# A change to a kernel

A Trainium2 kernel in raw Bass. Each change is traced through the code before it is run; then its result is given, and at the end why.

## The inputs

From the reference program:

~~~python
kernel_name = 'mk_vit_tower_d1_tok_img1024_r4_af52ec'
~~~

The reference program's inputs, by name, type and shape:

~~~text
x: float32 [16, 3, 96, 96]
L0_tok_W: float32 [256, 768]
L0_tok_b: float32 [256]
L0_tok_cls_token: float32 [1, 1, 256]
L0_tok_pos_embed: float32 [1, 37, 256]
L0_attn_W_Q: float32 [16, 64, 256]
L0_attn_W_K: float32 [16, 64, 256]
L0_attn_W_V: float32 [16, 64, 256]
L0_attn_W_O: float32 [16, 256, 64]
L0_attn_b_Q: float32 [16, 64]
L0_attn_b_K: float32 [16, 64]
L0_attn_b_V: float32 [16, 64]
L0_attn_b_O: float32 [256]
L0_ffn_W1: float32 [1024, 256]
L0_ffn_b1: float32 [1024]
L0_ffn_W2: float32 [256, 1024]
L0_ffn_b2: float32 [256]
~~~

## The kernel

This version passes the check below.

~~~python
import concourse.bass as bass
from concourse import mybir
from contextlib import ExitStack
from itertools import zip_longest
F32 = mybir.dt.float32
F32R = mybir.dt.float32r
ALU = mybir.AluOpType
ACT = mybir.ActivationFunctionType
AX = mybir.AxisListType
IMAGES, SEQ, DIM = 16, 37, 256
TOKENS = IMAGES * SEQ
PATCH_DIM = 3 * 16 * 16
KP = PATCH_DIM // 128
KD = DIM // 128
HEADS, HEAD_DIM = 16, 64
PAIRS = HEADS // 2
FF = 1024
FT = FF // 128
TILES = [(t, min(128, TOKENS - t)) for t in range(0, TOKENS, 128)]
NT = len(TILES)
PER_GROUP = 128 // SEQ
GROUP = PER_GROUP * SEQ
GROUPS = [(g, min(GROUP, TOKENS - g)) for g in range(0, TOKENS, GROUP)]
NG = len(GROUPS)
UNITS = 2 * NG
UW = GROUP + 1
HALF = TOKENS // 2
ZHALF = [(0, 3 * GROUP), (3 * GROUP, TOKENS)]
FFN_CHUNKS = [(0, 256, 0, 2), (256, TOKENS, 2, NT)]
PASSES_AT = [(3, 2), (2, 2), (2, 2), (2, 2), (2, 2), (1, 2), (0, 0)]
VALUES_AT = 3
SPLIT_AT = (1, 2)
EARLY = 4
QUERIES_AT, KEYS_AT = (1, 3), (4, 5)
EPS = 1e-5
SCALE = float(HEAD_DIM) ** -0.5
HIDDEN_KEY = -1e5 / SCALE
OTHER_IMAGE = -1e30
def vit_block(nc, xw, wqk, wv, wo, w1, w2, bias_cols, bias_rows, tok_bias, cls, pos, out):
    with ExitStack() as ctx:
        def sb(name, shape, dt=F32):
            return ctx.enter_context(nc.sbuf_tensor(name, shape, dt))
        def overlay(*specs):
            def size(spec):
                n = 1
                for d in spec[1][1:]:
                    n *= d
                return n
            held = max(range(len(specs)), key=lambda i: size(specs[i]))
            tensors = {}
            for i, spec in enumerate(specs):
                if i != held:
                    with nc.sbuf_tensor(*spec) as tensors[i]:
                        pass
            tensors[held] = sb(*specs[held])
            return [tensors[i] for i in range(len(specs))]
        def sem(name):
            return ctx.enter_context(nc.semaphore(name))
        XW = [128, KP, TOKENS + DIM]
        xw_sb, attn = overlay(("xw_sb", XW, F32), ("attn", [128, 3 * UNITS * UW], F32))
        xw_hi, z_hi = overlay(("xw_hi", XW, F32R), ("z_hi", [128, PAIRS * TOKENS], F32R))
        xw_lo, V, h_lo = overlay(("xw_lo", XW, F32R), ("V", [128, NG, FF], F32), ("h_lo", [128, FT, TOKENS], F32R))
        wqk_sb, h_hi = overlay(("wqk_sb", [128, (PAIRS + 1) * KD * 256], F32), ("h_hi", [128, FT, TOKENS], F32R))
        wv_sb = sb("wv_sb", [128, KD, FF])
        wv_split, z_lo = overlay(("wv_split", [128, 2 * KD, FF], F32R), ("z_lo", [128, PAIRS * TOKENS], F32R))
        wv_hi, wv_lo = wv_split[:, 0:KD, :], wv_split[:, KD:2 * KD, :]
        wo_sb = sb("wo_sb", [128, PAIRS * DIM])
        w1_sb, wo_hi = overlay(("w1_sb", [128, KD * FF], F32), ("wo_hi", [128, PAIRS * DIM], F32R))
        w2_sb, wo_lo = overlay(("w2_sb", [128, FT * DIM], F32), ("wo_lo", [128, PAIRS * DIM], F32R))
        cols = sb("cols", [128, 4 * 8])
        rows = sb("rows", [128, 2 * DIM])
        pos_sb, xn = overlay(("pos_sb", [SEQ, DIM], F32), ("xn", [128, NT, DIM], F32))
        first_sb = sb("first_sb", [SEQ, DIM])
        ident = sb("ident", [128, 128])
        first_hi, first_lo = sb("first_hi", [SEQ, DIM], F32R), sb("first_lo", [SEQ, DIM], F32R)
        onehot, pt = overlay(("onehot", [SEQ, TOKENS], F32R), ("pt", [GROUP, 4 * UW], F32))
        mask = sb("mask", [GROUP, UW])
        ones = sb("ones", [128, 128])
        power = sb("power", [128, 1])
        wqk_hi = [sb(f"wqk_hi{n}", [128, KD * 256], F32R) for n in range(2)]
        wqk_lo = [sb(f"wqk_lo{n}", [128, KD * 256], F32R) for n in range(2)]
        w1q, w2q = sb("w1q", [128, KD * FF], F32R), sb("w2q", [128, FT * DIM], F32R)
        below = wv_sb[:, :, :].rearrange("p k n -> p (k n)")
        absum = sb("absum", [128, 2])
        gate = sb("gate", [128, 4])
        h0 = sb("h0", [128, NT, DIM])
        h1 = sb("h1", [128, NT, DIM])
        stat = sb("stat", [128, NT, 6])
        mv = sb("mv", [128, NT, 2])
        ve = sb("ve", [128, NT])
        rs0, rs1 = sb("rs0", [128, NT]), sb("rs1", [128, NT])
        rt0, rt1 = sb("rt0", [128, NT]), sb("rt1", [128, NT])
        XC = GROUP * NG
        xn_hi, xn_lo = sb("xn_hi", [128, KD, XC], F32R), sb("xn_lo", [128, KD, XC], F32R)
        V = V[0:GROUP, :, :]
        Vp = [sb(f"Vp{n}", [GROUP, NG, 128]) for n in range(2)]
        HR = max(b - a for a, b, _, _ in FFN_CHUNKS)
        qk, late = overlay(("qk", [128, 4 * TOKENS], F32), ("late", [128, 2 * HR + NT * DIM], F32))
        QT = [qk[:, n * TOKENS:(n + 1) * TOKENS] for n in (0, 1)]
        KT = [qk[:, n * TOKENS:(n + 1) * TOKENS] for n in (2, 3)]
        hr = [late[:, n * HR:(n + 1) * HR] for n in range(2)]
        y = late[:, 2 * HR:].rearrange("p (i n) -> p i n", n=DIM)
        by_unit = attn[0:GROUP, :].rearrange("p (a u c) -> p a u c", a=3, c=UW)
        P = [by_unit[:, 0], by_unit[:, 1]]
        SM = by_unit[:, 2]
        nmax = sb("nmax", [GROUP, UNITS])
        rsum = sb("rsum", [GROUP, UNITS])
        rinv = sb("rinv", [GROUP, UNITS])
        PT = [pt[:, n * 2 * UW:(n + 1) * 2 * UW].rearrange("p (h q) -> p h q", h=2) for n in range(2)]
        B = [ctx.enter_context(nc.psum_tensor(f"bank{n}", [128, 512], F32)) for n in range(8)]
        S_BANK, T_BANK, Z_BANK, J_BANK = B[0:2], B[2:4], B[4:6], B[6:8]
        XT_BANK = [B[6:8], [B[3], B[5]]]
        O_BANK = [B[6], B[7], B[0], B[1], B[2]]
        U_BANK = [B[4], B[6], B[7]]
        D_BANK = [B[0], B[1], B[2], B[3], B[5]]
        ld_xw = [sem(f"ld_xw{k}") for k in range(KP)]
        ld_small, ld_cols, ld_rows = sem("ld_small"), sem("ld_cols"), sem("ld_rows")
        ld_wqk, ld_wv, ld_wo, ld_w1, ld_w2 = (sem(f"ld_{n}") for n in ("wqk", "wv", "wo", "w1", "w2"))
        filled = sem("filled")
        consts_ready = sem("consts_ready")
        zeros_ready = sem("zeros_ready")
        add_ready = sem("add_ready")
        xwh_done, xw_ready = sem("xwh_done"), sem("xw_ready")
        fh_done, first_ready = sem("fh_done"), sem("first_ready")
        woh_done, wo_ready = sem("woh_done"), sem("wo_ready")
        emb_done = sem("emb_done")
        h_ready = sem("h_ready")
        stat_done, mv_done, ve_ready = sem("stat_done"), sem("mv_done"), sem("ve_ready")
        pow_done, nt_a, rstd_ready = sem("pow_done"), sem("nt_a"), sem("rstd_ready")
        xn_done = sem("xn_done")
        xt_done = sem("xt_done")
        xh_done, xn_ready = sem("xh_done"), sem("xn_ready")
        wvh_done, wv_ready = sem("wvh_done"), sem("wv_ready")
        wqh_done, wq_ready = sem("wqh_done"), sem("wq_ready")
        abs_done, total_done, gam_done, gate_done, gate_ready = (
            sem(n) for n in ("abs_done", "total_done", "gam_done", "gate_done", "gate_ready"))
        below_done, wff_ready = sem("below_done"), sem("wff_ready")
        v_done = sem("v_done")
        va_ready, vd_ready = sem("va_ready"), sem("vd_ready")
        vp_ready = sem("vp_ready")
        proj_done = sem("proj_done")
        q_ready, k_ready = sem("q_ready"), sem("k_ready")
        s_done, sm_ready, exp_done = sem("s_done"), sem("sm_ready"), sem("exp_done")
        inv_ready, p_ready = sem("inv_ready"), sem("p_ready")
        t_done = sem("t_done")
        pt_ready = [sem("pt_even_ready"), sem("pt_odd_ready")]
        z_done, z_ready = [sem("z0_done"), sem("z1_done")], [sem("z0_ready"), sem("z1_ready")]
        zh_done = [sem("zh0_done"), sem("zh1_done")]
        hb0_ready, hb1_ready = sem("hb0_ready"), sem("hb1_ready")
        o_done = sem("o_done")
        f1_done, relu_done, hh_done, ff_ready = sem("f1_done"), sem("relu_done"), sem("hh_done"), sem("ff_ready")
        f2_done, y_ready, stored = sem("f2_done"), sem("y_ready"), sem("stored")
        block = ctx.enter_context(nc.Block())
        def cols_of(group_units, j):
            return cols[:, bass.ds(group_units * 8 + j, 1)]
        def steps(eng, step):
            step(0, 0)
            with eng.Fori(0, PAIRS // 2 - 1) as twice:
                step(twice * 2 + 1, 1)
                step(twice * 2 + 2, 0)
            step(PAIRS - 1, 1)
            step(PAIRS, 0)
        def count(eng, value):
            if not isinstance(value, int):
                eng.lower_val(value)
            return value
        def has(j, lo, hi):
            return lo <= j < hi if isinstance(j, int) else True
        @block.sync
        def _(sp):
            for k in range(KP):
                sp.dma_start(xw_sb[:, k, :], xw[k]).then_inc(ld_xw[k], 16)
            sp.dma_start(pos_sb[:, :], pos).then_inc(ld_small, 16)
            sp.dma_start(first_sb[0:1, :], cls).then_inc(ld_small, 16)
            sp.dma_start(first_sb[1:SEQ, :], tok_bias.broadcast_to([SEQ - 1, DIM])).then_inc(ld_small, 16)
            sp.dma_start(wv_sb[:, :, :], wv).then_inc(ld_wv, 16)
            sp.dma_start(cols[:, :], bias_cols).then_inc(ld_cols, 16)
            sp.dma_start(rows[:, :], bias_rows.broadcast_to([128, 2 * DIM])).then_inc(ld_rows, 16)
            sp.dma_start(w1_sb[:, :], w1).then_inc(ld_w1, 16)
            sp.dma_start(w2_sb[:, :], w2).then_inc(ld_w2, 16)
            sp.dma_start(wqk_sb[:, 0:PAIRS * KD * 256], wqk).then_inc(ld_wqk, 16)
            sp.dma_start(wo_sb[:, :], wo).then_inc(ld_wo, 16)
            for i, (t, n) in enumerate(TILES):
                sp.wait_ge(y_ready, i + 1)
                sp.dma_start(out[t:t + n, :], y[0:n, i, :]).then_inc(stored, 16)
            sp.wait_ge(stored, 16 * NT)
        @block.gpsimd
        def _(pool):
            pool.memset(onehot[:, :].bitcast(F32), 0.0).then_inc(filled, 1)
            pool.memset(ident[:, :], 0.0).then_inc(filled, 1)
            pool.memset(mask[:, :], 0.0).then_inc(filled, 1)
            pool.memset(power[:, :], -0.5).then_inc(filled, 1)
            pool.wait_ge(filled, 4)
            pool.affine_select(out=onehot[:, :], in_=onehot[:, :].bitcast(F32), compare_op=ALU.not_equal, fill=1.0, base=0,
                               pattern=[[0, IMAGES], [-1, SEQ]], channel_multiplier=1).then_inc(consts_ready, 1)
            pool.affine_select(out=ident[:, :], in_=ident[:, :], compare_op=ALU.not_equal, fill=1.0, base=0,
                               pattern=[[-1, 128]], channel_multiplier=1).then_inc(consts_ready, 1)
            mk = mask[:, 0:GROUP]
            pool.affine_select(out=mk, in_=mk, compare_op=ALU.is_ge, fill=HIDDEN_KEY, base=0,
                               pattern=[[-1, GROUP]], channel_multiplier=1).then_inc(filled, 1)
            pool.wait_ge(filled, 5)
            pool.affine_select(out=mk, in_=mk, compare_op=ALU.is_ge, fill=OTHER_IMAGE, base=0,
                               pattern=[[-SEQ, PER_GROUP], [0, SEQ]], channel_multiplier=1).then_inc(filled, 1)
            pool.wait_ge(filled, 6)
            pool.affine_select(out=mk, in_=mk, compare_op=ALU.is_ge, fill=OTHER_IMAGE, base=SEQ - 1,
                               pattern=[[SEQ, PER_GROUP], [0, SEQ]], channel_multiplier=-1).then_inc(consts_ready, 1)
            def inverse_root(i, rs):
                pool.wait_ge(ve_ready, i + 1)
                t = i % NT
                n = TILES[t][1]
                pool.tensor_tensor(rs[0:n, t:t + 1], ve[0:n, t:t + 1], power[0:n, :], ALU.pow).then_inc(pow_done, 1)
            for i in range(NT):
                inverse_root(i, rs0)
            pool.wait_ge(ld_rows, 16)
            for i, (t, n) in enumerate(TILES):
                pool.wait_ge(h_ready, i + 1)
                pool.wait_ge(xn_done, i + 1)
                pool.tensor_tensor(h0[0:n, i, :], h0[0:n, i, :], rows[0:n, 0:DIM], ALU.add).then_inc(hb0_ready, 1)
            pool.wait_ge(wff_ready, 2)
            pool.wait_ge(woh_done, 1)
            pool.tensor_tensor(wo_lo[:, :], wo_sb[:, :], wo_hi[:, :].bitcast(F32),
                               ALU.subtract).then_inc(wo_ready, 1)
            def step(j, par):
                if has(j, 0, PAIRS):
                    if isinstance(j, int) and j == 0:
                        pool.wait_ge(va_ready, NG)
                        pool.wait_ge(vd_ready, NG)
                    if has(j, 2, PAIRS):
                        pool.wait_ge(z_ready[1], j)
                    pool.tensor_copy(Vp[par][:, :, :], V[:, :, bass.ds(j * 128, 128)]).then_inc(vp_ready, 1)
                    for half, units, n in ((0, slice(0, 6), GROUP), (1, slice(6, 10), GROUP), (1, slice(10, 12), SEQ)):
                        pool.wait_ge(inv_ready, 2 * j + half + 1)
                        pool.wait_ge(exp_done, 12 * j + units.stop)
                        p = P[par][0:n, units, 0:n]
                        pool.tensor_tensor(p, p, rinv[0:n, units].unsqueeze(2).broadcast_to(list(p.shape)),
                                           ALU.mult).then_inc(p_ready, 1)
            steps(pool, step)
            for i, (t, n) in enumerate(TILES):
                inverse_root(NT + i, rs1)
            for i, (t, n) in enumerate(TILES):
                pool.wait_ge(h_ready, NT + i + 1)
                pool.wait_ge(xn_done, NT + i + 1)
                pool.tensor_tensor(h1[0:n, i, :], h1[0:n, i, :], rows[0:n, DIM:2 * DIM], ALU.add).then_inc(hb1_ready, 1)
        def transposed_hi(act, i):
            t, n = TILES[i % NT]
            act.wait_ge(xt_done, i + 1)
            bank = XT_BANK[i // NT][i % 2]
            act.activation(xn_hi[:, :, t:t + n], bank[:, 0:2 * 128].rearrange("p (k t) -> p k t", k=2)[:, :, 0:n],
                           ACT.Copy, scale=-0.5).then_inc(xh_done, 1)
        def relus(act, c, f0, f1):
            t0, t1, _, _ = FFN_CHUNKS[c]
            for f in range(f0, f1):
                act.wait_ge(f1_done, c * FT + f + 1)
                if c * FT + f >= 2:
                    act.wait_ge(ff_ready, c * FT + f - 1)
                act.activation(hr[f % 2][:, 0:t1 - t0], U_BANK[(c * FT + f) % 3][:, 0:t1 - t0], ACT.Relu,
                               bias=cols[:, 24 + f:25 + f]).then_inc(relu_done, 1)
        @block.scalar
        def _(act):
            for k in range(KP):
                act.wait_ge(ld_xw[k], 16)
                act.activation(xw_hi[:, k, :], xw_sb[:, k, :], ACT.Copy).then_inc(xwh_done, 1)
            act.wait_ge(ld_wv, 16)
            for k in range(KD):
                act.activation(wv_hi[:, k, :], wv_sb[:, k, :], ACT.Copy).then_inc(wvh_done, 1)
            for i, (t, n) in enumerate(TILES):
                act.wait_ge(stat_done, i + 1)
                act.activation(h0[0:n, i, :], B[i][0:n, 0:DIM], ACT.Copy).then_inc(h_ready, 1)
                if i >= 2:
                    transposed_hi(act, i - 2)
            for m in range(2):
                act.wait_ge((ld_w1, ld_w2)[m], 16)
                if m:
                    act.wait_ge(abs_done, m)
                else:
                    act.wait_ge(wv_ready, KD)
                act.activation(below, (w1_sb, w2_sb)[m][:, :], ACT.Abs,
                               accum_out=absum[:, m:m + 1]).then_inc(abs_done, 1)
            def values_a(g):
                act.wait_ge(v_done, 2 * g + 1)
                act.activation(V[:, g, 0:512], B[(2 * g) % 4][0:GROUP, :], ACT.Copy).then_inc(va_ready, 1)
            for g in range(NG - 1):
                if g < 2:
                    transposed_hi(act, NT - 2 + g)
                values_a(g)
            def queries(j, par, c):
                n = count(act, 4 * j + c + 1)
                act.wait_ge(ld_cols, 16)
                act.wait_ge(proj_done, n)
                act.activation(QT[par][:, c * HALF:(c + 1) * HALF], J_BANK[c][:, 0:HALF], ACT.Identity,
                               bias=cols_of(0, j)).then_inc(q_ready, 1)
            queries(0, 0, 0)
            queries(0, 0, 1)
            act.wait_ge(wff_ready, 1)
            act.wait_ge(ld_wo, 16)
            act.activation(wo_hi[:, :], wo_sb[:, :], ACT.Copy).then_inc(woh_done, 1)
            def attended_hi(j, half):
                a, b = ZHALF[half]
                n = count(act, j + 1)
                act.wait_ge(ld_cols, 16)
                act.wait_ge(z_done[half], n)
                act.activation(z_hi[:, bass.ds(j * TOKENS + a, b - a)], Z_BANK[half][:, 0:b - a], ACT.Identity,
                               bias=cols_of(2, j)).then_inc(zh_done[half], 1)
            def step(j, par):
                for g, (t, n) in enumerate(GROUPS):
                    if has(j, 1, PAIRS + 1) and g % 2:
                        act.wait_ge(t_done, 6 * (j - 1) + g + 1)
                        act.activation(PT[1][0:n, :, 0:n],
                                       T_BANK[1][0:n, 0:2 * UW].rearrange("p (h q) -> p h q", h=2)[:, :, 0:n],
                                       ACT.Copy).then_inc(pt_ready[1], 1)
                    if g in QUERIES_AT and has(j, 0, PAIRS - 1):
                        queries(j + 1, 1 - par, QUERIES_AT.index(g))
                    if has(j, 0, PAIRS):
                        for h in range(2):
                            u = 2 * g + h
                            act.wait_ge(sm_ready, 12 * j + u + 1)
                            act.activation(P[par][0:n, u, 0:n], SM[0:n, u, 0:n], ACT.Exp, bias=nmax[0:n, u:u + 1],
                                           scale=-1.0, accum_out=rsum[0:n, u:u + 1]).then_inc(exp_done, 1)
                    if isinstance(j, int) and j == 0 and g == VALUES_AT:
                        values_a(NG - 1)
                    if g == 4 and has(j, 1, PAIRS + 1):
                        attended_hi(j - 1, 0)
                if has(j, 1, PAIRS + 1):
                    attended_hi(j - 1, 1)
            steps(act, step)
            for i in range(NT - 2):
                transposed_hi(act, NT + i)
            relus(act, 0, 0, FT // 2)
            transposed_hi(act, 2 * NT - 2)
            relus(act, 0, FT // 2, FT)
            transposed_hi(act, 2 * NT - 1)
            relus(act, 1, 0, FT)
        def hidden(dve, c, f0, f1):
            t0, t1, _, _ = FFN_CHUNKS[c]
            for f in range(f0, f1):
                n = c * FT + f + 1
                r = hr[f % 2][:, 0:t1 - t0]
                dve.wait_ge(relu_done, n)
                dve.tensor_copy(h_hi[:, f, t0:t1], r).then_inc(hh_done, 1)
                dve.wait_ge(hh_done, n)
                dve.tensor_tensor(h_lo[:, f, t0:t1], r, h_hi[:, f, t0:t1].bitcast(F32),
                                  ALU.subtract).then_inc(ff_ready, 1)
        @block.vector
        def _(dve):
            dve.memset(ones[:, :], 1.0).then_inc(zeros_ready, 1)
            dve.memset(wqk_sb[:, PAIRS * KD * 256:], 0.0).then_inc(zeros_ready, 1)
            for k in range(KD):
                dve.memset(xn_hi[:, k, TOKENS:].bitcast(F32), 0.0).then_inc(zeros_ready, 1)
                dve.memset(xn_lo[:, k, TOKENS:].bitcast(F32), 0.0).then_inc(zeros_ready, 1)
            dve.memset(rsum[:, :], 1.0).then_inc(zeros_ready, 1)
            for n, free in enumerate((*pt_ready, *z_ready)):
                dve.memset(rinv[:, n:n + 1], 1.0).then_inc(free, 1)
            for k in range(KP):
                dve.wait_ge(xwh_done, k + 1)
                dve.tensor_tensor(xw_lo[:, k, :], xw_sb[:, k, :], xw_hi[:, k, :].bitcast(F32),
                                  ALU.subtract).then_inc(xw_ready, 1)
            dve.wait_ge(ld_small, 48)
            dve.tensor_tensor(first_sb[:, :], first_sb[:, :], pos_sb[:, :], ALU.add).then_inc(add_ready, 1)
            dve.wait_ge(add_ready, 1)
            dve.tensor_copy(first_hi[:, :], first_sb[:, :]).then_inc(fh_done, 1)
            dve.wait_ge(fh_done, 1)
            dve.tensor_tensor(first_lo[:, :], first_sb[:, :], first_hi[:, :].bitcast(F32),
                              ALU.subtract).then_inc(first_ready, 1)
            for k in range(KD):
                dve.wait_ge(wvh_done, k + 1)
                dve.tensor_tensor(wv_lo[:, k, :], wv_sb[:, k, :], wv_hi[:, k, :].bitcast(F32),
                                  ALU.subtract).then_inc(wv_ready, 1)
            def variance(i, src):
                t = i % NT
                n = TILES[t][1]
                dve.wait_ge(emb_done if i < NT else h_ready, i + 1)
                dve.bn_stats(stat[0:n, t, :], src).then_inc(stat_done, 1)
                yield
                dve.wait_ge(stat_done, i + 1)
                dve.bn_aggr(mv[0:n, t, :], stat[0:n, t, :]).then_inc(mv_done, 1)
                yield
                dve.wait_ge(mv_done, i + 1)
                dve.tensor_scalar(ve[0:n, t:t + 1], mv[0:n, t, 1:2], EPS, None, ALU.add).then_inc(ve_ready, 1)
                yield
            def normalise(i, h, rs, rt):
                t = i % NT
                n = TILES[t][1]
                r, w, v = rs[0:n, t:t + 1], rt[0:n, t:t + 1], ve[0:n, t:t + 1]
                dve.wait_ge(pow_done, i + 1)
                dve.scalar_tensor_tensor(w, r, r, v, ALU.mult, ALU.mult).then_inc(nt_a, 1)
                yield
                dve.wait_ge(nt_a, i + 1)
                dve.scalar_tensor_tensor(w, w, -3.0, r, ALU.add, ALU.mult).then_inc(rstd_ready, 1)
                yield
                dve.wait_ge(rstd_ready, i + 1)
                if i < NT:
                    dve.wait_ge(h_ready, i + 1)
                else:
                    dve.wait_ge(xt_done, i - NT + 1)
                dve.tensor_scalar(xn[0:n, t, :], h[0:n, t, :], mv[0:n, t, 0:1], w,
                                  ALU.subtract, ALU.mult).then_inc(xn_done, 1)
                yield
            def together(*chains):
                for parts in zip_longest(*chains):
                    pass
            def transposed_lo(i):
                t, n = TILES[i % NT]
                dve.wait_ge(xh_done, i + 1)
                src = XT_BANK[i // NT][i % 2][:, 0:2 * 128].rearrange("p (k t) -> p k t", k=2)[:, :, 0:n]
                dve.scalar_tensor_tensor(xn_lo[:, :, t:t + n], src, -0.5, xn_hi[:, :, t:t + n].bitcast(F32),
                                         ALU.mult, ALU.subtract).then_inc(xn_ready, 1)
            def split_pair(j, par):
                src = wqk_sb[:, bass.ds(j * (KD * 256), KD * 256)]
                dve.tensor_copy(wqk_hi[par][:, :], src).then_inc(wqh_done, 1)
                yield
                dve.wait_ge(wqh_done, j + 1)
                dve.tensor_tensor(wqk_lo[par][:, :], src, wqk_hi[par][:, :].bitcast(F32),
                                  ALU.subtract).then_inc(wq_ready, 1)
                yield
            for i in range(NT + 1):
                together(*([variance(i, B[i][0:TILES[i][1], 0:DIM])] if i < NT else []),
                         *([normalise(i - 1, h0, rs0, rt0)] if i else []))
                if 2 <= i < NT:
                    transposed_lo(i - 2)
            def ternary(m):
                src, dst = ((w1_sb, w1q), (w2_sb, w2q))[m]
                if m == 0:
                    dve.wait_ge(abs_done, 2)
                else:
                    dve.wait_ge(wff_ready, 1)
                dve.tensor_scalar(below, src[:, :], gate[:, 2 + m:3 + m], None, ALU.is_lt).then_inc(below_done, 1)
                dve.wait_ge(below_done, m + 1)
                dve.scalar_tensor_tensor(dst[:, :], src[:, :], gate[:, m:m + 1], below,
                                         ALU.is_gt, ALU.subtract).then_inc(wff_ready, 1)
            def values_b(g):
                dve.wait_ge(v_done, 2 * g + 2)
                dve.tensor_copy(V[:, g, 512:1024], B[(2 * g + 1) % 4][0:GROUP, :]).then_inc(vd_ready, 1)
            for g in range(NG - 1):
                if g < 2:
                    transposed_lo(NT - 2 + g)
                values_b(g)
                if g == 0:
                    dve.wait_ge(ld_wqk, 16)
                    together(split_pair(0, 0), split_pair(1, 1))
                if g == 1:
                    dve.wait_ge(total_done, 1)
                    dve.tensor_scalar(gate[:, 0:2], Z_BANK[0][:, 0:2], 1.0 / (DIM * FF), EPS,
                                      ALU.mult, ALU.add).then_inc(gam_done, 1)
                    dve.wait_ge(gam_done, 1)
                    dve.tensor_scalar(gate[:, 2:4], gate[:, 0:2], -0.5, None, ALU.mult).then_inc(gate_done, 1)
                    dve.wait_ge(gate_done, 1)
                    dve.tensor_scalar(gate[:, 0:2], gate[:, 0:2], 0.5, None, ALU.mult).then_inc(gate_ready, 1)
                    dve.wait_ge(gate_ready, 1)
                if g in (1, 2):
                    ternary(g - 1)
            def keys(j, par, c):
                dve.wait_ge(proj_done, 4 * j + c + 3)
                if isinstance(j, int) and j == 0 and c == 0:
                    dve.wait_ge(ld_cols, 16)
                dve.tensor_scalar(KT[par][:, c * HALF:(c + 1) * HALF], J_BANK[c][:, 0:HALF],
                                  cols_of(1, j), None, ALU.add).then_inc(k_ready, 1)
            keys(0, 0, 0)
            keys(0, 0, 1)
            def inverse_sums(j, half):
                u = slice(6 * half, 6 * half + 6)
                dve.wait_ge(exp_done, 12 * j + 6 * half + 6)
                if has(j, 1, PAIRS):
                    dve.wait_ge(p_ready, 3 * j - 2 + 2 * half)
                dve.reciprocal(rinv[:, u], rsum[:, u]).then_inc(inv_ready, 1)
            def masked_scores(j, g):
                t, n = GROUPS[g]
                for h in range(2):
                    u = 2 * g + h
                    if has(j, 1, PAIRS):
                        dve.wait_ge(exp_done, 12 * (j - 1) + u + 1)
                    n_done = count(dve, 12 * j + u + 1)
                    dve.wait_ge(consts_ready, 3)
                    dve.wait_ge(s_done, n_done)
                    dve.tensor_tensor_reduce(
                        out=SM[0:n, u, 0:n], in0=S_BANK[h][0:n, 0:n], in1=mask[0:n, 0:n], scale=-SCALE,
                        scalar=1e38, op0=ALU.add, op1=ALU.min, accum_out=nmax[0:n, u:u + 1],
                    ).then_inc(sm_ready, 1)
            def even_transposed(j, g):
                n = GROUPS[g][1]
                dve.wait_ge(t_done, 6 * j + g + 1)
                dve.tensor_copy(PT[0][0:n, :, 0:n],
                                T_BANK[0][0:n, 0:2 * UW].rearrange("p (h q) -> p h q", h=2)[:, :, 0:n]
                                ).then_inc(pt_ready[0], 1)
            def step(j, par):
                split = iter(())
                for g in range(NG):
                    if g in (2, 4) and has(j, 1, PAIRS + 1):
                        even_transposed(j - 1, g)
                    if has(j, 0, PAIRS):
                        masked_scores(j, g)
                    if g == SPLIT_AT[0] and has(j, 0, PAIRS - 1):
                        dve.wait_ge(proj_done, 4 * (j + 1))
                        if has(j, 0, PAIRS - 2):
                            split = split_pair(j + 2, par)
                    if g in SPLIT_AT:
                        next(split, None)
                    if g in KEYS_AT and has(j, 0, PAIRS - 1):
                        keys(j + 1, 1 - par, KEYS_AT.index(g))
                    if g == 4 and has(j, 1, PAIRS + 1):
                        attended_lo(j - 1, 0)
                    if g == 3 and has(j, 0, PAIRS):
                        inverse_sums(j, 0)
                    if g == VALUES_AT and isinstance(j, int) and j == 0:
                        values_b(NG - 1)
                if has(j, 0, PAIRS):
                    inverse_sums(j, 1)
                    even_transposed(j, 0)
                if has(j, 1, PAIRS + 1):
                    attended_lo(j - 1, 1)
            def attended_lo(j, half):
                a, b = ZHALF[half]
                at = bass.ds(j * TOKENS + a, b - a)
                n = count(dve, j + 1)
                dve.wait_ge(ld_cols, 16)
                dve.wait_ge(zh_done[half], n)
                dve.scalar_tensor_tensor(z_lo[:, at], Z_BANK[half][:, 0:b - a], cols_of(2, j), z_hi[:, at].bitcast(F32),
                                         ALU.add, ALU.subtract).then_inc(z_ready[half], 1)
            steps(dve, step)
            def residual(i):
                t, n = TILES[i]
                dve.wait_ge(o_done, i + 1)
                dve.wait_ge(hb0_ready, i + 1)
                dve.tensor_tensor(h1[0:n, i, :], O_BANK[i][0:n, 0:DIM], h0[0:n, i, :], ALU.add).then_inc(h_ready, 1)
            for i in range(NT):
                residual(i)
                together(variance(NT + i, h1[0:TILES[i][1], i, :]))
                if i >= 2:
                    transposed_lo(NT + i - 2)
                together(normalise(NT + i, h1, rs1, rt1))
            hidden(dve, 0, 0, FT // 2)
            transposed_lo(2 * NT - 2)
            hidden(dve, 0, FT // 2, FT)
            transposed_lo(2 * NT - 1)
            hidden(dve, 1, 0, FT)
            for i, (t, n) in enumerate(TILES):
                dve.wait_ge(f2_done, i + 1)
                dve.wait_ge(hb1_ready, i + 1)
                dve.tensor_tensor(y[0:n, i, :], D_BANK[i][0:n, 0:DIM], h1[0:n, i, :], ALU.add).then_inc(y_ready, 1)
        @block.tensor
        def _(pe):
            mm = nc.tensor.matmul
            def finish(passes):
                for _ in passes:
                    pass
            def embed(i, k):
                t, n = TILES[i]
                for m, (a, b) in enumerate(((xw_hi, xw_hi), (xw_hi, xw_lo), (xw_lo, xw_hi))):
                    mm(B[i][0:n, 0:DIM], a[:, k, t:t + n], b[:, k, TOKENS:], start=(k == 0 and m == 0), stop=False)
            def transposes(i):
                t, n = TILES[i % NT]
                pe.wait_ge(xn_done, i + 1)
                if i % NT >= 2:
                    pe.wait_ge(xn_ready, i - 1)
                bank = XT_BANK[i // NT][i % 2]
                for k in range(KD):
                    last = nc.tensor.transpose(bank[:, k * 128:k * 128 + n], xn[0:n, i % NT, k * 128:k * 128 + 128],
                                               ident[0:n, 0:n])
                last.then_inc(xt_done, 1)
            def values(g):
                for half in range(2):
                    if 2 * g + half >= 4:
                        pe.wait_ge((va_ready, vd_ready)[half], g - 1)
                    c = slice(half * 512, half * 512 + 512)
                    terms = [(k, a, b) for k in range(KD) for a, b in ((xn_hi, wv_hi), (xn_hi, wv_lo), (xn_lo, wv_hi))]
                    for m, (k, a, b) in enumerate(terms):
                        last = mm(B[(2 * g + half) % 4][0:GROUP, :], a[:, k, g * GROUP:(g + 1) * GROUP], b[:, k, c],
                                  start=(m == 0), stop=(m == len(terms) - 1))
                        if m == len(terms) - 1:
                            last.then_inc(v_done, 1)
                        yield
            for k in range(EARLY):
                pe.wait_ge(xw_ready, k + 1)
                for i in range(NT):
                    embed(i, k)
            for i, (t, n) in enumerate(TILES):
                for k in range(EARLY, KP):
                    if i == 0:
                        pe.wait_ge(xw_ready, k + 1)
                    embed(i, k)
                if i == 0:
                    pe.wait_ge(first_ready, 1)
                    pe.wait_ge(consts_ready, 2)
                mm(B[i][0:n, 0:DIM], onehot[:, t:t + n], first_hi[:, :], start=False, stop=False)
                mm(B[i][0:n, 0:DIM], onehot[:, t:t + n], first_lo[:, :], start=False, stop=True).then_inc(emb_done, 1)
                if i >= 2:
                    transposes(i - 2)
            pe.wait_ge(zeros_ready, 7)
            pe.wait_ge(wv_ready, KD)
            pe.wait_ge(h_ready, NT)
            for g in range(NG - 1):
                pe.wait_ge(xn_ready, min(NT, g + 1))
                finish(values(g))
                if g < 2:
                    transposes(NT - 2 + g)
                if g == 1:
                    pe.wait_ge(abs_done, 2)
                    mm(Z_BANK[0][:, 0:2], ones[:, :], absum[:, :], start=True, stop=True).then_inc(total_done, 1)
            def projection(j, par):
                for c in range(4):
                    what, half = c // 2, c % 2
                    if c == 0:
                        pe.wait_ge(wq_ready, j + 1)
                    if what:
                        pe.wait_ge(q_ready, 2 * j + half + 1)
                    elif has(j, 1, PAIRS):
                        pe.wait_ge(k_ready, 2 * j + half - 1)
                    tok = slice(half * HALF, (half + 1) * HALF)
                    terms = [(k, a, b) for k in range(KD) for a, b in
                             ((wqk_hi[par], xn_hi), (wqk_hi[par], xn_lo), (wqk_lo[par], xn_hi))]
                    for m, (k, a, b) in enumerate(terms):
                        w = slice(k * 256 + what * 128, k * 256 + what * 128 + 128)
                        last = mm(J_BANK[half][:, 0:HALF], a[:, w], b[:, k, tok],
                                  start=(m == 0), stop=(m == len(terms) - 1))
                        if m == len(terms) - 1:
                            last.then_inc(proj_done, 1)
                        yield
            finish(projection(0, 0))
            def scores(j, par, g):
                t, n = GROUPS[g]
                if g == 0:
                    pe.wait_ge(q_ready, 2 * j + 2)
                    pe.wait_ge(k_ready, 2 * j + 2)
                for h in range(2):
                    if g >= 1 or has(j, 1, PAIRS):
                        read = count(pe, 12 * j + 2 * g + h - 1)
                        if g == NG - 1:
                            pe.wait_ge(ld_cols, 16)
                        pe.wait_ge(sm_ready, read)
                    elif h == 0:
                        pe.wait_ge(va_ready, NG - 1)
                        pe.wait_ge(vd_ready, NG - 1)
                    d = slice(64 * h, 64 * h + 64)
                    mm(S_BANK[h][0:n, 0:n], QT[par][d, t:t + n], KT[par][d, t:t + n],
                       start=True, stop=True).then_inc(s_done, 1)
            def probs_transposed(j, par, g):
                t, n = GROUPS[g]
                divided = count(pe, 3 * j + (1, 1, 1, 2, 2, 3)[g])
                read = count(pe, 3 * j + g // 2 + 1)
                pe.wait_ge(consts_ready, 2)
                if g in (0, 3, 5):
                    pe.wait_ge(p_ready, divided)
                if g >= 2 or has(j, 1, PAIRS):
                    pe.wait_ge(pt_ready[g % 2], read)
                for h in range(2):
                    last = nc.tensor.transpose(T_BANK[g % 2][0:n, h * UW:h * UW + n], P[par][0:n, 2 * g + h, 0:n],
                                               ident[0:n, 0:n])
                last.then_inc(t_done, 1)
            def attend(j, par, g):
                t, n = GROUPS[g]
                half, at = g // 3, t - ZHALF[g // 3][0]
                if g == 0:
                    pe.wait_ge(vp_ready, j + 1)
                if g == 0 and isinstance(j, int) and j == 0:
                    pe.wait_ge(gam_done, 1)
                if g % 3 == 0 and has(j, 1, PAIRS):
                    pe.wait_ge(z_ready[half], j + 1)
                here = count(pe, 3 * j + g // 2 + 2)
                if g == NG - 1:
                    pe.wait_ge(ld_cols, 16)
                pe.wait_ge(pt_ready[g % 2], here)
                for h in range(2):
                    last = mm(Z_BANK[half][64 * h:64 * h + 64, at:at + n], Vp[par][0:n, g, 64 * h:64 * h + 64],
                              PT[g % 2][0:n, h, 0:n], start=True, stop=True)
                if g % 3 == 2:
                    last.then_inc(z_done[half], 1)
            def output(i, pairs):
                t, n = TILES[i]
                for j in pairs:
                    if j == 0:
                        pe.wait_ge(wo_ready, 1)
                        if i == 0:
                            pe.wait_ge(k_ready, 2 * PAIRS)
                        if i == 2:
                            pe.wait_ge(sm_ready, UNITS * PAIRS)
                        if i == 4:
                            pe.wait_ge(pt_ready[0], 3 * PAIRS + 1)
                    pe.wait_ge(z_ready[0], j + 2)
                    if t + n > ZHALF[0][1]:
                        pe.wait_ge(z_ready[1], j + 2)
                    tok, w = slice(j * TOKENS + t, j * TOKENS + t + n), slice(j * DIM, (j + 1) * DIM)
                    for m, (a, b) in enumerate(((z_hi, wo_hi), (z_hi, wo_lo), (z_lo, wo_hi))):
                        last = mm(O_BANK[i][0:n, 0:DIM], a[:, tok], b[:, w],
                                  start=(j == 0 and m == 0), stop=(j == PAIRS - 1 and m == 2))
                        if j == PAIRS - 1 and m == 2:
                            last.then_inc(o_done, 1)
                        yield
            def step(j, par):
                last_values = values(NG - 1) if isinstance(j, int) and j == 0 else iter(())
                if has(j, 0, PAIRS - 1):
                    passes = projection(j + 1, 1 - par)
                elif j == PAIRS - 1:
                    passes = (p for i in range(2) for p in output(i, range(PAIRS - 3)))
                else:
                    passes = (p for i, pairs in ((0, range(PAIRS - 3, PAIRS - 1)), (1, range(PAIRS - 3, PAIRS - 1)),
                                                 (2, range(PAIRS - 1))) for p in output(i, pairs))
                for g in range(NG + 1):
                    for _ in range(PASSES_AT[g][0]):
                        next(passes, None)
                    if g < NG and has(j, 1, PAIRS + 1):
                        probs_transposed(j - 1, 1 - par, g)
                    if not has(j, 0, PAIRS):
                        for _ in range(3):
                            next(passes, None)
                    if g >= 1 and has(j, 1, PAIRS + 1):
                        attend(j - 1, 1 - par, g - 1)
                    if g < NG and has(j, 0, PAIRS):
                        scores(j, par, g)
                    for _ in range(4):
                        next(last_values, None)
                    for _ in range(PASSES_AT[g][1]):
                        next(passes, None)
                if not has(j, 0, PAIRS - 1):
                    for _ in passes:
                        pass
            steps(pe, step)
            def up(c, f):
                t0, t1, _, i1 = FFN_CHUNKS[c]
                n = c * FT + f
                if f == 0:
                    pe.wait_ge(xn_ready, NT + i1)
                if n >= 3:
                    pe.wait_ge(relu_done, n - 2)
                terms = [(k, b) for k in range(KD) for b in (xn_hi, xn_lo)]
                for m, (k, b) in enumerate(terms):
                    last = mm(U_BANK[n % 3][:, 0:t1 - t0], w1q[:, k * FF + f * 128:k * FF + f * 128 + 128], b[:, k, t0:t1],
                              start=(m == 0), stop=(m == len(terms) - 1))
                last.then_inc(f1_done, 1)
            def down(i):
                t, n = TILES[i]
                pe.wait_ge(ff_ready, FT if i < FFN_CHUNKS[0][3] else 2 * FT)
                if i < 3:
                    pe.wait_ge(h_ready, NT + 3 + i)
                for f in range(FT):
                    for m, a in enumerate((h_hi, h_lo)):
                        last = mm(D_BANK[i][0:n, 0:DIM], a[:, f, t:t + n], w2q[:, f * DIM:(f + 1) * DIM],
                                  start=(f == 0 and m == 0), stop=(f == FT - 1 and m == 1))
                        if f == FT - 1 and m == 1:
                            last.then_inc(f2_done, 1)
                        yield
            finish(output(0, range(PAIRS - 1, PAIRS)))
            finish(output(1, range(PAIRS - 1, PAIRS)))
            finish(output(2, range(PAIRS - 1, PAIRS)))
            pe.wait_ge(pt_ready[1], 3 * PAIRS + 1)
            transposes(NT)
            finish(output(3, range(PAIRS)))
            transposes(NT + 1)
            finish(output(4, range(PAIRS)))
            transposes(NT + 2)
            pe.wait_ge(wff_ready, 2)
            for f in range(FT):
                up(0, f)
                if f % 4 == 3:
                    transposes(NT + 3 + f // 4)
            downs = (p for i in range(FFN_CHUNKS[0][3]) for p in down(i))
            for f in range(FT):
                up(1, f)
                for _ in range(7 if f >= 3 else 0):
                    next(downs, None)
            finish(downs)
            for i in range(FFN_CHUNKS[0][3], NT):
                finish(down(i))
def kernel(**inputs):
    import numpy as np
    import concourse.bacc as bacc
    from concourse.bass_utils import run_bass_kernel_spmd
    def two(a, width):
        return np.ascontiguousarray(a.reshape(-1, 128, width).transpose(1, 0, 2))
    g = {k: np.asarray(v) for k, v in inputs.items()}
    p = g["x"].reshape(IMAGES, 3, 6, 16, 6, 16).transpose(0, 2, 4, 1, 3, 5).reshape(IMAGES, SEQ - 1, PATCH_DIM)
    tok = np.zeros((IMAGES, SEQ, PATCH_DIM), p.dtype)
    tok[:, 1:] = p
    xt = tok.reshape(TOKENS, PATCH_DIM).T.reshape(KP, 128, TOKENS)
    wt = g["L0_tok_W"].T.reshape(KP, 128, DIM)
    wq, wk, wvt = (g[f"L0_attn_W_{n}"].reshape(HEADS * HEAD_DIM, DIM).T for n in "QKV")
    wqk = np.stack([a.reshape(KD, 128, PAIRS, 128) for a in (wq, wk)], 3)
    arrays = {
        "xw": np.ascontiguousarray(np.concatenate([xt, wt], 2)),
        "wqk": np.ascontiguousarray(wqk.transpose(1, 2, 0, 3, 4)).reshape(128, PAIRS * KD * 256),
        "wv": two(wvt, FF),
        "wo": two(g["L0_attn_W_O"].transpose(0, 2, 1).reshape(HEADS * HEAD_DIM, DIM), DIM).reshape(128, PAIRS * DIM),
        "w1": two(g["L0_ffn_W1"].T, FF).reshape(128, KD * FF),
        "w2": two(g["L0_ffn_W2"].T, DIM).reshape(128, FT * DIM),
        "bias_cols": np.ascontiguousarray(np.concatenate(
            [g[n].reshape(8, 128).T for n in ("L0_attn_b_Q", "L0_attn_b_K", "L0_attn_b_V", "L0_ffn_b1")], 1)),
        "bias_rows": np.concatenate([g["L0_attn_b_O"], g["L0_ffn_b2"]]).reshape(1, 2 * DIM),
        "tok_bias": g["L0_tok_b"].reshape(1, DIM),
        "cls": g["L0_tok_cls_token"].reshape(1, DIM),
        "pos": np.ascontiguousarray(g["L0_tok_pos_embed"].reshape(SEQ, DIM)),
    }
    nc = bacc.Bacc("TRN2", target_bir_lowering=False, num_devices=1)
    args = [nc.dram_tensor(f"in_{n}", a.shape, mybir.dt.from_np(a.dtype), kind="ExternalInput").ap()
            for n, a in arrays.items()]
    out = nc.dram_tensor("out", (TOKENS, DIM), F32, kind="ExternalOutput").ap()
    vit_block(nc, *args, out)
    r = run_bass_kernel_spmd(nc, [{f"in_{n}": a for n, a in arrays.items()}], core_ids=[0])
    return r.results[0]["out"].reshape(IMAGES, SEQ, DIM)
~~~

## The check

Each version is built for the chip and then run in the instruction-level simulator with its race detector on. The run must end, and the outputs must be finite and agree with the reference within bounds. A version can fail by a data race, a semaphore race, a deadlock, NaN or inf, wrong values, a read of memory that it has not written, or a refusal by the build. The simulator fills memory that was never written with NaN and refuses most reads of bytes that still belong to an earlier tile.

## Change 1, to the kernel above

~~~diff
--- before.py
+++ after.py
@@ -180,6 +180,16 @@
             sp.dma_start(w2_sb[:, :], w2).then_inc(ld_w2, 16)
             sp.dma_start(wqk_sb[:, 0:PAIRS * KD * 256], wqk).then_inc(ld_wqk, 16)
             sp.dma_start(wo_sb[:, :], wo).then_inc(ld_wo, 16)
+            def step(j, par):
+                if has(j, 0, PAIRS):
+                    if isinstance(j, int) and j == 0:
+                        sp.wait_ge(va_ready, NG)
+                        sp.wait_ge(vd_ready, NG)
+                    else:
+                        sp.wait_ge(z_ready[1], j)
+                        sp.wait_ge(vp_ready, 16 * j)
+                    sp.dma_start(Vp[par][:, :, :], V[:, :, bass.ds(j * 128, 128)]).then_inc(vp_ready, 16)
+            steps(sp, step)
             for i, (t, n) in enumerate(TILES):
                 sp.wait_ge(y_ready, i + 1)
                 sp.dma_start(out[t:t + n, :], y[0:n, i, :]).then_inc(stored, 16)
@@ -222,12 +232,6 @@
                                ALU.subtract).then_inc(wo_ready, 1)
             def step(j, par):
                 if has(j, 0, PAIRS):
-                    if isinstance(j, int) and j == 0:
-                        pool.wait_ge(va_ready, NG)
-                        pool.wait_ge(vd_ready, NG)
-                    if has(j, 2, PAIRS):
-                        pool.wait_ge(z_ready[1], j)
-                    pool.tensor_copy(Vp[par][:, :, :], V[:, :, bass.ds(j * 128, 128)]).then_inc(vp_ready, 1)
                     for half, units, n in ((0, slice(0, 6), GROUP), (1, slice(6, 10), GROUP), (1, slice(10, 12), SEQ)):
                         pool.wait_ge(inv_ready, 2 * j + half + 1)
                         pool.wait_ge(exp_done, 12 * j + units.stop)
@@ -649,7 +653,7 @@
                 t, n = GROUPS[g]
                 half, at = g // 3, t - ZHALF[g // 3][0]
                 if g == 0:
-                    pe.wait_ge(vp_ready, j + 1)
+                    pe.wait_ge(vp_ready, 16 * (j + 1))
                 if g == 0 and isinstance(j, int) and j == 0:
                     pe.wait_ge(gam_done, 1)
                 if g % 3 == 0 and has(j, 1, PAIRS):
~~~

### Trace

**Step 1. The diff, hunk by hunk.**
- Hunk 1 (sync): adds a `step` run by `steps(sp, step)`. It holds an SBUF-to-SBUF DMA from `V[:, :, ds(j*128, 128)]` into `Vp[par]` (shape [111, 6, 128], fp32) with `vp_ready += 16`, and waits on `va_ready`, `vd_ready`, `z_ready[1]` and `vp_ready`. It adds a `Fori` loop on SP.
- Hunk 2 (gpsimd): removes the waits on `va_ready`, `vd_ready`, `z_ready[1]` and the `tensor_copy` into `Vp[par]`.
- Hunk 3 (tensor, `attend`): the `vp_ready` wait goes from `j + 1` to `16 * (j + 1)`.

**Step 2. Trips.** `Fori(0, 3)` gives the (j, par) sequence (0,0), (1,1), (2,0), (3,1), (4,0), (5,1), (6,0), (7,1), (8,0). For j = 1 to 6, j is a register value and `has` is True. For j = 8, `has(8, 0, 8)` is False. Eight DMAs are issued and `vp_ready` ends at 128. The last read is `attend(7, ...)` in PE step 8, which waits for 16·8 = 128. The counts agree. Column offsets run from 0 to 896 with width 128, inside FF = 1024.

**Step 3. Is V written before the DMA reads it?** `values_a(g)` runs for g = 0..4 and once more at `VALUES_AT` in step 0, so `va_ready` reaches 6 = NG. `values_b` brings `vd_ready` to 6 the same way. DMA 0 follows both waits, and later DMAs come from the same SP sequencer after it has passed them. The rows of group 5 beyond token 592 come from the zeroed tails of `xn_hi`/`xn_lo`, and all 111 rows are copied out of PSUM. Every byte of the source is written.

**Step 4. Can two DMAs share `vp_ready` in flight?** The Trainium skill, "DMA: Bandwidth & Descriptors", warns that a count on a semaphore shared by two DMAs in flight can be met by a mix of their increments, and that only the full 16 means the data landed. Here `sp.wait_ge(vp_ready, 16 * j)` stands before DMA j: DMA 1 needs 16, DMA 4 needs 64, DMA 7 needs 112. Each DMA starts only after the previous one is complete, so the values 16, 32, …, 128 are each reached by one DMA's completion. PE's wait `16 * (j + 1)` therefore means DMA j landed. This line is the one that makes the single semaphore sound.

**Step 5. Overwrite of `Vp[par]` while PE reads it.** DMA j writes the buffer that `attend(j-2, par, g)` reads for g = 0..5. `z_ready[1]` starts at 1 from `dve.memset(rinv[:, n:n + 1], 1.0).then_inc(free, 1)`, and `attended_lo(m, 1)` raises it to m + 2.
- j = 1: waits for 1, met by the memset; `Vp[1]` has no earlier reader.
- j = 2: waits for 2, which is `attended_lo(0, 1)`. That follows `zh_done[1]`, then `z_done[1] >= 1`, set on the last matmul of `attend(0, 0, 5)`.
- j = 7: waits for 7, which is `attended_lo(5, 1)`, after `attend(5, 1, 5)`.

The Trainium skill, "TensorE: Matmul & The Clock Gate", states that matmuls start and end in program order, so the last matmul of g = 5 covers the reads of g = 0..4. The write-after-write on `Vp[par]` is covered by the chain of step 4. No reader of j − 2 remains when DMA j starts.

**Step 6. Deadlock.** DMA j needs `attended_lo(j-2, 1)`, at the end of DVE step j − 1. That needs PE step j − 1 to run `attend(j-2)`, which waits for DMA j − 2 only. PE first needs DMA j in step j + 1, at g = 1. DMA 0 needs PE's `values(5)` in step 0, which waits on no `vp_ready`. SP issues all input loads before the new loop, and the stores after it wait on `y_ready`, which comes after attention. The dependence points backwards by two trips, with no cycle.

**Step 7. What did the removed gpsimd waits also guard?** The block lost three waits. The remaining work in the step is `pool.tensor_tensor(p, p, rinv...)`, which touches `P[par]` and `rinv`.
- `va_ready`, `vd_ready`: these concern V, which gpsimd no longer reads.
- `z_ready[1] >= j` also ordered the write of `P[par]` after PE's transposes of trip j − 2. Is that order kept? The multiply waits `exp_done >= 12j + units.stop`. The Exp waits `sm_ready >= 12j + u + 1`, and `masked_scores` waits `s_done`, set on the matmul `scores(j, par, g)` in PE step j. `probs_transposed(j-2, ...)` was issued in PE step j − 1, earlier among in-order matmuls. The chain through `exp_done` keeps it.
- Neighbours on gpsimd: consecutive multiplies write disjoint units, and trip j versus j − 2 on the same units is ordered through `p_ready`, PE and the chain above. `rinv` is guarded by `inv_ready` and by `p_ready` on the DVE side, both untouched.

**Step 8. V is overlaid by `h_lo`.** `hidden` writes `h_lo` on DVE over the bytes of V. Is DMA 7's read finished? `hidden` waits `relu_done`, which follows `f1_done` from `up`, issued on PE after `attend(7, 1, 0)` passed `vp_ready >= 128`. All eight DMAs are complete by then. The earlier tenant `xw_lo` is unaffected. Both lifetimes hold.

**Step 9. Legality on SP.** The copy is fp32 to fp32 with no cast or accumulate, which the same DMA page assigns to SP or ACT. Both sides are SBUF, and the partition is dim 0 alone; the middle dim steps 1024 and 128 elements inside a row. Runs are 512 bytes, 111 × 6 = 666 descriptors per side, far below 65,535 per engine. The increment is 16. No memory or semaphore is added. In the loop the source offset is a register value, and the two waits take register values on two consecutive lines. Whether SP lowers a register offset on an SBUF source, the Trainium skill does not say. The builder's handling of adjacent register waits on SP is not printed and is not guessed at.

**Step 10. Weighing.** No data race, mixed count or cycle follows from the printed lines, and the bytes landing in `Vp` equal those of the old copy. The riskiest new access is the DMA write into `Vp[par]` under a shared semaphore, closed by `sp.wait_ge(vp_ready, 16 * j)` for the count and `sp.wait_ge(z_ready[1], j)` for the earlier readers. The residual risk lies in the lowering of the register-addressed DMA and waits inside SP's loop, which could surface as a build refusal. The forecast is a pass.

Verdict before the run: it passes the check (chance of passing: 77 in 100).

### Result

The version failed with a data race.

~~~text
PsumBankConflict: PSUM bank conflict (core 0): PE WRITE(bank2) and the earlier Activation READ(bank2) both use PSUM bank 2, partitions 0-31, and nothing orders them: the earlier instruction is Activation instruction #39 and engine PE is only synchronized with Activation instructions through #36.
Prior Instruction I-360 : ACT Activation wait:S[v_done]>=11 out=[dt.float32@V_set+5120:[[6144, 111], [1, 512]]] in=[dt.float32@bank2_set:[[512, 111], [1, 512]], 0, 1, 0] func=ActivationFunctionType.Copy  update:S[va_ready]++1
Current Instruction I-1816 :  PE Matmult wait:S[pt_even_ready]>=R[PE_tmp_1811] out=[dt.float32@bank2_set:[[512, 111], [1, 111]]] in=[dt.float32@ident_set:[[128, 111], [1, 111]], dt.float32@attn_set:[[4032, 111], [1, 111]]] start_tensor_calc=True stop_tensor_calc=True is_transpose=True tile_size=(128, 128) tile_position=(0, 0) 
~~~

## Trying a fix

The message puts PE's transpose into bank 2, the first of `probs_transposed(0, 0, 0)`, against Activation's `values_a(5)`, which reads `B[10 % 4]`, also bank 2. PE is synchronized through Activation #36, `queries(1, 1, 1)`; two Exps follow, then the read, #39. Before change 1, gpsimd waited `va_ready >= NG` ahead of its first multiply, so PE's `p_ready >= 1` carried the order. Hunk 2 removed that wait; the remaining `exp_done >= 6` covers groups 0 to 2 only. Step 7 saw V alone in it. A repair has to order #39 before `p_ready` reaches 1. A wait in PE would serve too, but gpsimd's old wait restores the original chain. Bank 3 needs nothing: `k_ready >= 3` in `projection(2)` follows `values_b(5)` on DVE.

~~~diff
--- before.py
+++ after.py
@@ -233,4 +233,6 @@
             def step(j, par):
                 if has(j, 0, PAIRS):
+                    if isinstance(j, int) and j == 0:
+                        pool.wait_ge(va_ready, NG)
                     for half, units, n in ((0, slice(0, 6), GROUP), (1, slice(6, 10), GROUP), (1, slice(10, 12), SEQ)):
                         pool.wait_ge(inv_ready, 2 * j + half + 1)
~~~

The first multiply again follows the sixth `va_ready`, so `p_ready >= 1` puts PE's write of bank 2 after the read. The wait stood there before the change and stays outside the loop, so it adds no cycle and no register. Later trips write the bank only after DVE's `pt_ready[0]`. The remaining risk is the DMA with a register offset in SP's loop, which the first fault may have hidden; its counts and readers hold by steps 4 and 5. Chance of passing: 87 in 100.

The patched version passed the check.

The run confirms that gpsimd's wait restores the order, and that the SP loop with its register-addressed DMA builds and passes; the patched version was not run on a chip. It cures the fault and keeps the DMA on SP. It makes gpsimd's first multiply wait for Activation's last copy into `V`, which the multiply itself does not need. The order is needed only before PE's transpose: to put #39 before `p_ready` reaches 1 is one way to get it, not, as written above, what a repair has to do. `vd_ready` was left out, and the pass agrees with the reading of bank 3.

## Why change 1 failed

The rule is in the Trainium skill, "PSUM — Partial Sum Buffer": two engines must be kept apart per bank and quadrant. Before the change `pool.wait_ge(va_ready, NG)` protected the pair; the change moved that wait to SP, whose `vp_ready` PE awaits only in `attend`, after this transpose. A chip is exposed too (not run): an overlap raises `PSUM_COLLISION`, and a late copy puts transposed probabilities into `V`.

The trace in hindsight. Step 7 went wrong: "`va_ready`, `vd_ready`: these concern V, which gpsimd no longer reads." It assumed that the wait guards only what the producer writes, and followed a chain to PE for `z_ready[1]` but not for these two. No step checked when a PSUM bank is reused; step 3 names the copy out of PSUM but not its bank. Setting `B[(2 * g) % 4]` at g = 5 beside `T_BANK`, which is `B[2:4]` in `S_BANK, T_BANK, Z_BANK, J_BANK = B[0:2], B[2:4], B[4:6], B[6:8]`, and listing the waits of `probs_transposed(0, 0, 0)` would have shown the gap.

Step 10's "No data race, mixed count or cycle follows from the printed lines" is therefore false. Its "the bytes landing in `Vp` equal those of the old copy" holds only if the copy into `V` runs before the transpose. The access that failed was an old one, not the new DMA write that it called the riskiest. The build refusal that it named as residual risk did not occur, and the patched version passes with SP's register offset and adjacent waits unchanged. The deciding counts of steps 2, 4 and 5 hold.

To carry over. When a wait moves from one engine to another, list what its producer reads as well as writes, PSUM banks under their other names included, and check every consumer of the semaphores that the old engine raised after that wait.
